# A change to a kernel

A Trainium2 kernel in raw Bass. Each change is traced through the code before it is run; then its result is given, and at the end why.

## The inputs

From the reference program:

~~~python
kernel_name = 'mk_dlrm_tower_d1_rec_r8_303dd6'
~~~

The reference program's inputs, by name, type and shape:

~~~text
dense_ctx: float32 [1024, 16]
ids: int32 [1024, 32]
tbl_0: float32 [12500, 64]
tbl_1: float32 [125000, 64]
tbl_2: float32 [1000, 64]
tbl_3: float32 [12500, 64]
tbl_4: float32 [12500, 64]
tbl_5: float32 [125000, 64]
tbl_6: float32 [12500, 64]
tbl_7: float32 [125000, 64]
tbl_8: float32 [1000, 64]
tbl_9: float32 [1000, 64]
tbl_10: float32 [1000, 64]
tbl_11: float32 [1000, 64]
tbl_12: float32 [1250, 64]
tbl_13: float32 [1000, 64]
tbl_14: float32 [1250, 64]
tbl_15: float32 [12500, 64]
tbl_16: float32 [1250, 64]
tbl_17: float32 [1000, 64]
tbl_18: float32 [12500, 64]
tbl_19: float32 [1250, 64]
tbl_20: float32 [12500, 64]
tbl_21: float32 [12500, 64]
tbl_22: float32 [1250, 64]
tbl_23: float32 [1000, 64]
tbl_24: float32 [1250, 64]
tbl_25: float32 [1250, 64]
tbl_26: float32 [1000, 64]
tbl_27: float32 [1000, 64]
tbl_28: float32 [1000, 64]
tbl_29: float32 [1000, 64]
tbl_30: float32 [1000, 64]
tbl_31: float32 [1000, 64]
W_top1: float32 [512, 512]
b_top1: float32 [512]
W_top2: float32 [512, 256]
b_top2: float32 [256]
W_top3: float32 [256, 1]
L0_rec_kernel: float32 [64, 496, 64]
~~~

## The kernel

This version passes the check below.

~~~python
from contextlib import ExitStack
from dataclasses import dataclass
import numpy as np
import concourse.bass as bass
from concourse import mybir
F32 = mybir.dt.float32
I32 = mybir.dt.int32
ALU = mybir.AluOpType
ACT = mybir.ActivationFunctionType
AX_X = mybir.AxisListType.X
P = 128
FIELDS = 32
EMBED = 64
BATCH = 1024
DENSE = 16
HID1, HID2 = 512, 256
TILES = BATCH // P
PAIRS = FIELDS * (FIELDS - 1) // 2
HALVES = 2
SLOTS = 8
BANK = SLOTS * EMBED
GROUPS = 4
GROUP = FIELDS // GROUPS
GROUP_PAIRS = GROUP // 2
@dataclass(frozen=True)
class Work:
    lower: tuple
    upper: tuple
    products: tuple
    slots: int = SLOTS
    def pieces(self):
        both = [(0, *p) for p in self.lower], [(1, *p) for p in self.upper]
        return [p for k in range(2) for side in both for p in side[k:k + 1]]
def full(m, c):
    return Work(((m, 0, SLOTS),), ((m, 0, SLOTS),), ((0, SLOTS, SLOTS * c, SLOTS * c),))
def own_first(g):
    m, f = GROUP_PAIRS * g, GROUP * g
    return Work(((m + 1, 0, 3), (m + 2, 3, 4)), ((m + 1, 0, 2), (m + 2, 2, 5)),
                ((0, 2, f, f), (2, 1, f + 3, f + 4), (3, 4, f, f)), 7)
def own_last(g):
    m, f = GROUP_PAIRS * g, GROUP * g
    return Work(((m, 0, 1), (m + 3, 1, 6)), ((m + 3, 0, 7),), ((0, 1, f + 1, f + 6), (1, 6, f, f)), 7)
def plan_blocks():
    def fulls(m):
        return [full(m, c) for c in range(m // GROUP_PAIRS)]
    blocks = [
        own_first(0), own_last(0), *fulls(4), *fulls(5), *fulls(6), own_first(1), *fulls(7), own_last(1),
        *fulls(8), *fulls(9), *fulls(10), own_first(2), *fulls(11), own_last(2),
        *fulls(12), *fulls(13), *fulls(14), own_first(3), *fulls(15)[:2], own_last(3), *fulls(15)[2:]]
    order = "SSSTTSSSTSSTTTST" "TSTSSSTTTSTSTTST"
    plan = list(zip(blocks, [kind == "T" for kind in order], strict=True))
    assert all(len(b.products) == 1 for b, turned in plan if turned)
    return plan
PLAN = plan_blocks()
BLOCKS = [b for b, _ in PLAN]
TURNED = [t for _, t in PLAN]
NB = len(BLOCKS)
NT = sum(TURNED)
NS = NB - NT
K_AT = [EMBED * sum(b.slots for b in BLOCKS[:n]) for n in range(NB + 1)]
T_INDEX = [sum(TURNED[:n]) for n in range(NB)]
S_INDEX = [n - T_INDEX[n] for n in range(NB)]
TURNED_AT = [n for n in range(NB) if TURNED[n]]
FIRST_PARTS = [(0, 4), (4, 6), (6, 8), (8, 10), (10, 12), (12, 14), (14, 16)]
SECOND_PARTS = [(0, 4), (4, 8), (8, 12), (12, 16)]
PARTS = [(0, 8), (8, 12), (12, 16)]
def parts_of(t):
    return (FIRST_PARTS, SECOND_PARTS)[t] if t < 2 else PARTS
def part_of(parts, n):
    return next(p for p, (_, stop) in enumerate(parts) if max(piece[0] for piece in BLOCKS[n].lower) < stop)
LOW = SLOTS // 2
ON_DVE = 4
USLOTS = 3
SRING = 5
TRING = 13
EMBS = 2
GATHER_AT = [
    ("u", 9), ("u", 10), ("u", 12), ("mlp", 2), ("u", 13), ("u", 14), ("u", 15), ("u", 17), ("u", 18), ("mlp", 3),
    ("u", 19), ("u", 21), ("u", 22), ("pick", 0), ("pick", 3), ("u", 24), ("u", 26), ("pick", 4), ("pick", 7),
    ("u", 28), ("u", 29), ("u", 31), ("pick", 10)]
OWN_GATHER_AT = [
    ("u", 0), ("u", 1), ("u", 3), ("pick", 15), ("u", 4), ("u", 5), ("u", 6), ("u", 8), ("mlp", 0)]
FIRST_GATHERS = {10: ("turn", 0), 12: ("u", 0), 14: ("u", 1), 16: ("turn", 1), 18: ("u", 2), 20: ("u", 3),
                 21: ("turn", 2), 22: ("u", 4), 23: ("u", 5), 24: ("u", 6), 25: ("turn", 3), 26: ("u", 7),
                 27: ("u", 8), 28: ("u", 9), 29: ("turn", 4), 30: ("u", 10), 31: ("u", 11)}
SECOND_GATHERS = [
    ("u", 12), ("u", 13), ("u", 14), ("u", 15), ("turn", 5), ("u", 16), ("u", 17), ("u", 18), ("u", 19), ("u", 20),
    ("turn", 6), ("u", 21), ("u", 22), ("u", 24), ("u", 25), ("pick", 1), ("u", 26), ("u", 27), ("pick", 5),
    ("u", 28), ("u", 29), ("u", 30), ("u", 31)]
assert len(GATHER_AT) + len(OWN_GATHER_AT) == FIELDS and len(SECOND_GATHERS) == len(GATHER_AT)
def gather_step(t, f):
    early = f < len(GATHER_AT)
    tile, step = (t - 1, GATHER_AT[f]) if early else (t, OWN_GATHER_AT[f - len(GATHER_AT)])
    return tile, step
def places(n):
    b = BLOCKS[n]
    found = []
    for half, side in enumerate((b.lower, b.upper)):
        with_k = {at + d: 2 * m + half for m, at, w in side for d in range(w)}
        other = {p[0] + d: p[2 + half] + d for p in b.products for d in range(p[1])}
        found += [(half * SLOTS + s, with_k[s], other[s]) for s in range(b.slots)]
    return found
def act_slots(n):
    return [s for s, _, _ in places(n)][:HALVES * BLOCKS[n].slots - ON_DVE]
ACT_COLUMN = [sum(len(act_slots(k)) for k in range(n) if not TURNED[k]) for n in range(NB)]
ON_ACT = sum(len(act_slots(n)) for n in range(NB) if not TURNED[n])
STRAIGHT = ON_ACT + NS * ON_DVE
S_CHUNKS = (STRAIGHT + DENSE) // P
T_CHUNKS = NT * HALVES * SLOTS // P
CHUNKS = S_CHUNKS + T_CHUNKS
QUAD = 32
PICK = T_CHUNKS * P
assert (STRAIGHT + DENSE) % P == 0 and (NT * HALVES * SLOTS) % P == 0 and CHUNKS == 4
def sum_place(b, half, d):
    return d % T_CHUNKS, QUAD * (half * HALVES + d // T_CHUNKS), b
def pair_row(i, j):
    i, j = min(i, j), max(i, j)
    return i * (2 * FIELDS - i - 1) // 2 + j - i - 1
def w1_rows():
    rows = [None] * (T_CHUNKS * P)
    for n in range(NB):
        if TURNED[n]:
            for s, j, i in places(n):
                chunk, quad, place = sum_place(T_INDEX[n], s // SLOTS, s % SLOTS // 2)
                rows[chunk * P + quad + 2 * place + s % 2] = pair_row(i, j)
    straight = [n for n in range(NB) if not TURNED[n]]
    rows += [pair_row(i, j) for n in straight for s, i, j in places(n) if s in act_slots(n)]
    rows += [pair_row(i, j) for n in straight for s, i, j in places(n) if s not in act_slots(n)]
    return rows + list(range(PAIRS, PAIRS + DENSE))
K_PER_LOAD = 2
K_WITH_PART = [4, 6, 8, 10, 12, 14, 16]
FIRST_TURN_AT = {0: 0, 2: 1, 4: 2, 7: 3, 10: 4, 16: 5, 21: 6}
EARLY_TURN_AT = 27
FIRST_EARLY_TURN_AT = 28
SECOND_TURN_AT = {0: 1, 5: 2, 12: 3}
TURN_AT = {3: 1, 12: 2}
def own_turns(t):
    return SECOND_TURN_AT if t == 1 else TURN_AT
def early_turn(t, n):
    return t + 1 < TILES and n == (EARLY_TURN_AT if t else FIRST_EARLY_TURN_AT)
def slot_uses():
    uses = []
    for t in range(TILES):
        for n in range(NB):
            if t == 0 and n in FIRST_TURN_AT:
                uses.append(("turn", 0, FIRST_TURN_AT[n]))
            uses.append(("u", t, n))
            if t > 0 and n in own_turns(t):
                uses.append(("turn", t, own_turns(t)[n]))
            if early_turn(t, n):
                uses.append(("turn", t + 1, 0))
    return uses
SLOT_USE = {use: at for at, use in enumerate(slot_uses())}
def used(t, n):
    return SLOT_USE["u", t, n] + 1
def turned(t, n):
    return SLOT_USE["turn", t, part_of(parts_of(t), n)] + 1
assert all(turned(t, n) < used(t, n) for t in range(TILES) for n in range(NB))
PORTION = NT // 4
LATE_SPREAD_AT, HIDDEN1_AT, LATE_HIDDEN1_AT, HIDDEN2_AT, SUMS_AT, LATE_SUMS_AT, SPREAD_AT = 3, 8, 12, 18, 23, 27, 31
LAST_SPREAD_AT = 29
PICKS_AT = [SUMS_AT, LATE_SUMS_AT, SPREAD_AT, LATE_SPREAD_AT]
MLP_STEPS_AT = [HIDDEN1_AT, HIDDEN1_AT, LATE_HIDDEN1_AT, HIDDEN2_AT]
STEPS = 3
LOGIT = CHUNKS - 1
def build(nc, ids, tables, k_pairs, dense, w1, b1, w2, b2, w3, ident, pick, out):
    with ExitStack() as ctx:
        def sb(name, shape, dt=F32):
            return ctx.enter_context(nc.sbuf_tensor(name, shape, dt))
        def sem(name):
            return ctx.enter_context(nc.semaphore(name))
        k_sb = sb("k_sb", [P, K_AT[NB]])
        emb = [sb(f"emb{u}", [P, FIELDS * EMBED]) for u in range(EMBS)]
        emb_t = [sb(f"emb_t{u}", [P, FIELDS // 2, P]) for u in range(2)]
        prod_s = [sb(f"prod_s{s}", [P, HALVES * BANK]) for s in range(SRING)]
        prod_t = [sb(f"prod_t{s}", [P, HALVES * BANK]) for s in range(TRING)]
        h0 = [sb(f"h0_{t}", [P, STRAIGHT + DENSE]) for t in range(TILES)]
        h0_t = sb("h0_t", [P, CHUNKS, P])
        h1_t = sb("h1_t", [P, 4, P])
        h2_t = sb("h2_t", [P, 2, P])
        y_row = sb("y_row", [1, BATCH])
        w1_sb = sb("w1_sb", [P, 4, HID1])
        w2_sb = sb("w2_sb", [P, 4, HID2])
        w3_sb = sb("w3_sb", [P, 2])
        b1_sb = sb("b1_sb", [P, 4])
        b2_sb = sb("b2_sb", [P, 2])
        id_sb = sb("id_sb", [P, P])
        pick_sb = sb("pick_sb", [P, 62])
        ids_sb = sb("ids_sb", [P, TILES, FIELDS], I32)
        u_ps = [ctx.enter_context(nc.psum_tensor(f"u_ps{s}", [P, HALVES * BANK], F32)) for s in range(USLOTS)]
        side_ps = ctx.enter_context(nc.psum_tensor("side_ps", [P, 4, P], F32))
        acc_ps = ctx.enter_context(nc.psum_tensor("acc_ps", [P, 2, 2 * P], F32))
        first_ids_loaded = sem("first_ids_loaded")
        ids_loaded = sem("ids_loaded")
        id_loaded = sem("id_loaded")
        pick_loaded = sem("pick_loaded")
        weights_loaded = sem("weights_loaded")
        dense_loaded = sem("dense_loaded")
        first_gathered = [sem(f"first_gathered{p}") for p in range(len(FIRST_PARTS))]
        second_gathered = [sem(f"second_gathered{p}") for p in range(len(SECOND_PARTS))]
        gathered = [[sem(f"gathered{b}_{p}") for p in range(len(PARTS))] for b in range(EMBS)]
        k_loaded = [sem(f"k_loaded{c}") for c in range(K_WITH_PART[-1])]
        slot_filled = sem("slot_filled")
        slot_emptied = sem("slot_emptied")
        summed_v = sem("summed_v")
        summed_a = sem("summed_a")
        acc_copied = sem("acc_copied")
        picked = sem("picked")
        mlp_mm = sem("mlp_mm")
        mlp_step = sem("mlp_step")
        logit_mm = sem("logit_mm")
        side_copied = sem("side_copied")
        last_turned = sem("last_turned")
        last_copied = sem("last_copied")
        last_h1_mm = sem("last_h1_mm")
        last_h1_a = sem("last_h1_a")
        last_h1_v = sem("last_h1_v")
        last_h2_mm = sem("last_h2_mm")
        last_h2_a = sem("last_h2_a")
        last_h2_v = sem("last_h2_v")
        y_copied = sem("y_copied")
        stored = sem("stored")
        last = TILES - 1
        h1_ps = [u_ps[SLOT_USE["u", last, n] % USLOTS][:, half * BANK:half * BANK + P]
                 for n in (NB - 3, NB - 2) for half in range(2)]
        h2_ps = [u_ps[SLOT_USE["u", last, NB - 1] % USLOTS][:, half * BANK:half * BANK + P] for half in range(2)]
        spread_ps = acc_ps[:, (last + 1) % 2].rearrange("p (c b) -> p c b", c=S_CHUNKS)
        block = ctx.enter_context(nc.Block())
        @block.gpsimd
        def _(pool):
            pool.wait_ge(first_ids_loaded, 16)
            for t in range(TILES):
                if t == 1:
                    pool.wait_ge(ids_loaded, 16)
                for f in range(FIELDS):
                    part = next(p for p, (_, stop) in enumerate(parts_of(t)) if f < 2 * stop)
                    arrived = (first_gathered, second_gathered)[t][part] if t < 2 else gathered[t % EMBS][part]
                    if t == 0 and f in FIRST_GATHERS or t == 1 and f < len(SECOND_GATHERS):
                        kind, at = SECOND_GATHERS[f] if t else FIRST_GATHERS[f]
                        if kind == "pick":
                            pool.wait_ge(picked, at + 1)
                        else:
                            pool.wait_ge(slot_emptied, SLOT_USE[kind, 0, at] + 1)
                    elif t > 0:
                        tile, (kind, at) = gather_step(t, f)
                        if kind == "u":
                            pool.wait_ge(slot_filled, used(tile, at))
                        elif kind == "pick":
                            of = tile - 1 if at >= 3 * PORTION else tile
                            pool.wait_ge(picked, of * NT + at + 1)
                        else:
                            pool.wait_ge(mlp_step, (tile - 1) * len(MLP_STEPS_AT) + at + 1)
                    nc.gpsimd.indirect_dma_start(
                        emb[t % EMBS][:, f * EMBED:(f + 1) * EMBED], None, tables[f],
                        bass.IndirectOffsetOnAxis(ap=ids_sb[:, t, f:f + 1], axis=0),
                    ).then_inc(arrived, 16)
        @block.sync
        def _(sp):
            by_tile = ids.rearrange("(t p) f -> p t f", p=P)
            sp.dma_start(ids_sb[:, 0], by_tile[:, 0]).then_inc(first_ids_loaded, 16)
            sp.dma_start(id_sb[:], ident).then_inc(id_loaded, 16)
            sp.dma_start(ids_sb[:, 1:], by_tile[:, 1:]).then_inc(ids_loaded, 16)
            c = 0
            for p, stop in enumerate(K_WITH_PART):
                while c < stop:
                    if c == 1 or (c > 1 and c == K_WITH_PART[p - 1]):
                        first, last = FIRST_PARTS[p]
                        sp.wait_ge(first_gathered[p], 16 * 2 * (last - first))
                    cols = slice(K_AT[c * K_PER_LOAD], K_AT[min((c + 1) * K_PER_LOAD, NB)])
                    sp.dma_start(k_sb[:, cols], k_pairs[:, cols]).then_inc(k_loaded[c], 16)
                    c += 1
            sp.dma_start(pick_sb[:], pick).then_inc(pick_loaded, 16)
            for t in range(TILES):
                sp.dma_start(h0[t][:, STRAIGHT:], dense[bass.ts(t, P), :]).then_inc(dense_loaded, 16)
            sp.dma_start(w1_sb[:], w1.rearrange("(c p) n -> p c n", p=P)).then_inc(weights_loaded, 16)
            sp.dma_start(w2_sb[:], w2.rearrange("(c p) n -> p c n", p=P)).then_inc(weights_loaded, 16)
            sp.dma_start(w3_sb[:], w3).then_inc(weights_loaded, 16)
            sp.dma_start(b1_sb[:], b1).then_inc(weights_loaded, 16)
            sp.dma_start(b2_sb[:], b2).then_inc(weights_loaded, 16)
            for t in range(TILES):
                sp.wait_ge(y_copied, t + 1)
                sp.dma_start(out[:, bass.ts(t, P)], y_row[:, bass.ts(t, P)]).then_inc(stored, 16)
            sp.wait_ge(stored, 16 * TILES)
        @block.scalar
        def _(act):
            def sum_block(t, n):
                act.wait_ge(slot_emptied, used(t, n))
                product = prod_s[(t * NS + S_INDEX[n]) % SRING]
                for at, s in enumerate(act_slots(n)):
                    slot = product[:, s * EMBED:(s + 1) * EMBED]
                    column = ACT_COLUMN[n] + at
                    done = nc.scalar.activation(slot, slot, ACT.Copy, accum_out=acc_ps[:, t % 2, column:column + 1])
                done.then_inc(summed_a, 1)
            def copy_acc(t):
                act.wait_ge(summed_a, (t + 1) * NS)
                nc.scalar.activation(h0[t][:, :ON_ACT], acc_ps[:, t % 2, :ON_ACT], ACT.Copy).then_inc(acc_copied, 1)
            def copy_spread(t):
                act.wait_ge(mlp_mm, 3 * t + 1)
                nc.scalar.activation(h0_t[:], side_ps[:], ACT.Copy).then_inc(side_copied, 1)
            def hidden1(t):
                act.wait_ge(mlp_mm, 3 * t + 2)
                for m in range(4):
                    done = nc.scalar.activation(h1_t[:, m], side_ps[:, m], ACT.Relu, bias=b1_sb[:, m:m + 1])
                done.then_inc(side_copied, 1)
            def hidden2(t):
                act.wait_ge(mlp_mm, 3 * t + 3)
                for m in range(2):
                    done = nc.scalar.activation(h2_t[:, m], side_ps[:, m], ACT.Relu, bias=b2_sb[:, m:m + 1])
                done.then_inc(side_copied, 1)
            def copy_logit(t):
                act.wait_ge(logit_mm, t + 1)
                if t + 1 < TILES:
                    act.wait_ge(picked, (t + 1) * NT + PORTION)
                nc.scalar.activation(y_row[:, bass.ts(t, P)], side_ps[0:1, LOGIT], ACT.Copy).then_inc(y_copied, 1)
            for t in range(TILES):
                if t == 1:
                    act.wait_ge(weights_loaded, 80)
                for n in range(NB):
                    if t > 0 and n == SUMS_AT:
                        copy_logit(t - 1)
                    if not TURNED[n]:
                        sum_block(t, n)
                    if t > 0 and n == 0:
                        copy_acc(t - 1)
                    if t > 0 and n == LATE_SPREAD_AT:
                        copy_spread(t - 1)
                    if t > 0 and n == LATE_HIDDEN1_AT:
                        hidden1(t - 1)
                    if t > 0 and n == HIDDEN2_AT:
                        hidden2(t - 1)
            copy_acc(last)
            act.wait_ge(last_turned, 1)
            nc.scalar.activation(h0_t[:, T_CHUNKS:], spread_ps, ACT.Copy).then_inc(last_copied, 1)
            act.wait_ge(picked, TILES * NT)
            nc.scalar.activation(h0_t[:, :T_CHUNKS], side_ps[:, :T_CHUNKS], ACT.Copy).then_inc(last_copied, 1)
            for m in (0, 2):
                act.wait_ge(last_h1_mm, m + 1)
                nc.scalar.activation(h1_t[:, m], h1_ps[m], ACT.Relu, bias=b1_sb[:, m:m + 1]).then_inc(last_h1_a, 1)
            act.wait_ge(last_h2_mm, 1)
            nc.scalar.activation(h2_t[:, 0], h2_ps[0], ACT.Relu, bias=b2_sb[:, 0:1]).then_inc(last_h2_a, 1)
            copy_logit(last)
        @block.vector
        def _(dve):
            def copy_turned(t, part):
                at = SLOT_USE["turn", t, part]
                dve.wait_ge(slot_filled, at + 1)
                first, last = parts_of(t)[part]
                turned_half = u_ps[at % USLOTS][:].rearrange("p (h m b) -> p m h b", h=HALVES, b=P // 2)
                nc.vector.tensor_copy(emb_t[t % 2][:, first:last, :].rearrange("p m (h b) -> p m h b", h=HALVES),
                                      turned_half[:, :last - first]).then_inc(slot_emptied, 1)
            def multiply(t, n):
                at = SLOT_USE["u", t, n]
                dve.wait_ge(slot_filled, at + 1)
                u = u_ps[at % USLOTS][:].rearrange("p (h x) -> p h x", h=HALVES)
                if TURNED[n]:
                    at = t * NT + T_INDEX[n]
                    if at >= TRING:
                        dve.wait_ge(picked, at - TRING + 1)
                    (_, _, i0, _), = BLOCKS[n].products
                    low = emb_t[t % 2][:, i0 // 2:i0 // 2 + LOW, :].rearrange("p k b -> p (k b)")
                    done = nc.vector.tensor_tensor(
                        prod_t[at % TRING][:].rearrange("p (h x) -> p h x", h=HALVES), u,
                        low.unsqueeze(1).to_broadcast([P, HALVES, BANK]), ALU.mult)
                else:
                    at = t * NS + S_INDEX[n]
                    if at >= SRING:
                        dve.wait_ge(summed_a, at - SRING + 1)
                        dve.wait_ge(summed_v, at - SRING + 1)
                    product = prod_s[at % SRING][:].rearrange("p (h x) -> p h x", h=HALVES)
                    by_field = emb[t % EMBS][:].rearrange("p (f e) -> p f e", e=EMBED)
                    for s, w, lower, upper in BLOCKS[n].products:
                        cols = slice(s * EMBED, (s + w) * EMBED)
                        if lower == upper:
                            low = emb[t % EMBS][:, lower * EMBED:(lower + w) * EMBED]
                            low = low.unsqueeze(1).to_broadcast([P, HALVES, w * EMBED])
                        else:
                            low = by_field[:, lower:upper + 1:upper - lower]
                        done = nc.vector.tensor_tensor(product[:, :, cols], u[:, :, cols], low, ALU.mult)
                done.then_inc(slot_emptied, 1)
            def sum_block(t, n):
                dve.wait_ge(slot_emptied, used(t, n))
                product = prod_s[(t * NS + S_INDEX[n]) % SRING]
                stop = (SLOTS + BLOCKS[n].slots) * EMBED
                cols = slice(stop - ON_DVE * EMBED, stop)
                column = ON_ACT + S_INDEX[n] * ON_DVE
                nc.vector.tensor_reduce(h0[t][:, column:column + ON_DVE],
                                        product[:, cols].rearrange("p (n e) -> p n e", e=EMBED), AX_X, ALU.add,
                                        ).then_inc(summed_v, 1)
            for t in range(TILES):
                for n in range(NB):
                    if t == 0 and n in FIRST_TURN_AT:
                        copy_turned(0, FIRST_TURN_AT[n])
                    multiply(t, n)
                    if t > 0 and n in own_turns(t):
                        copy_turned(t, own_turns(t)[n])
                    if early_turn(t, n):
                        copy_turned(t + 1, 0)
                    if n > 0 and not TURNED[n - 1]:
                        sum_block(t, n - 1)
                if not TURNED[NB - 1]:
                    sum_block(t, NB - 1)
            dve.wait_ge(weights_loaded, 80)
            for m in (1, 3):
                dve.wait_ge(last_h1_mm, m + 1)
                nc.vector.tensor_scalar(h1_t[:, m], h1_ps[m], b1_sb[:, m:m + 1], 0.0, ALU.add, ALU.max,
                                        ).then_inc(last_h1_v, 1)
            dve.wait_ge(last_h2_mm, 2)
            nc.vector.tensor_scalar(h2_t[:, 1], h2_ps[1], b2_sb[:, 1:2], 0.0, ALU.add, ALU.max).then_inc(last_h2_v, 1)
        @block.tensor
        def _(pe):
            def slot_free(at):
                if at >= USLOTS:
                    pe.wait_ge(slot_emptied, at - USLOTS + 1)
                return u_ps[at % USLOTS]
            def turn_part(t, part):
                first, stop = parts_of(t)[part]
                if t < 2:
                    pe.wait_ge((first_gathered, second_gathered)[t][part], 16 * 2 * (stop - first))
                else:
                    pe.wait_ge(gathered[t % EMBS][part], 16 * 2 * (stop - first) * (t // EMBS))
                u = slot_free(SLOT_USE["turn", t, part])
                for m in range(first, stop):
                    for half in range(HALVES):
                        rows = slice(half * P // 2, (half + 1) * P // 2)
                        at = half * BANK + (m - first) * P // 2
                        done = nc.tensor.transpose(u[:, at:at + P // 2],
                                                   emb[t % EMBS][rows, 2 * m * EMBED:(2 * m + 2) * EMBED],
                                                   id_sb[rows, rows])
                done.then_inc(slot_filled, 1)
            def block_u(t, n):
                pe.wait_ge(slot_emptied, turned(t, n))
                u = slot_free(SLOT_USE["u", t, n])
                if t == 0:
                    pe.wait_ge(k_loaded[n // K_PER_LOAD], 16)
                if TURNED[n]:
                    (m, _, _), = BLOCKS[n].lower
                    for d in range(LOW):
                        for half in range(HALVES):
                            rows = slice(half * EMBED, (half + 1) * EMBED)
                            done = nc.tensor.matmul(
                                u[:, half * BANK + d * P:half * BANK + (d + 1) * P],
                                k_sb[rows, K_AT[n] + d * P:K_AT[n] + (d + 1) * P],
                                emb_t[t % 2][rows, m], start=True, stop=True)
                else:
                    for half, m, s, w in BLOCKS[n].pieces():
                        rows = slice(half * EMBED, (half + 1) * EMBED)
                        done = nc.tensor.matmul(
                            u[:, half * BANK + s * EMBED:half * BANK + (s + w) * EMBED], emb_t[t % 2][rows, m],
                            k_sb[rows, K_AT[n] + s * EMBED:K_AT[n] + (s + w) * EMBED], start=True, stop=True)
                done.then_inc(slot_filled, 1)
            def pick_sums(t, first, stop):
                for b in range(first, stop):
                    at = t * NT + b
                    pe.wait_ge(slot_emptied, used(t, TURNED_AT[b]))
                    for half in range(HALVES):
                        for d in range(0, LOW, T_CHUNKS):
                            _, quad, place = sum_place(b, half, d)
                            cols = slice(half * BANK + d * P, half * BANK + d * P + PICK)
                            done = nc.tensor.matmul(
                                side_ps[quad:quad + QUAD, :T_CHUNKS].rearrange("p c b -> p (c b)"),
                                pick_sb[:, 30 - 2 * place:62 - 2 * place], prod_t[at % TRING][:, cols],
                                start=(b == 0), stop=(b == NT - 1))
                    done.then_inc(picked, 1)
            def sums(t):
                if t > 0:
                    logit(t - 1)
                pick_sums(t, 0, PORTION)
            def late_sums(t):
                if t > 0:
                    pe.wait_ge(y_copied, t)
                pick_sums(t, PORTION, 2 * PORTION)
            def late_spread(t):
                pick_sums(t, 3 * PORTION, NT)
                spread_straight(t, side_ps[:, T_CHUNKS:]).then_inc(mlp_mm, 1)
            def spread_straight(t, to):
                pe.wait_ge(summed_v, (t + 1) * NS)
                pe.wait_ge(acc_copied, t + 1)
                for c in range(S_CHUNKS):
                    done = nc.tensor.transpose(to[:, c], h0[t][:, c * P:(c + 1) * P], id_sb[:])
                return done
            def hidden1(t, portion):
                if portion == 0:
                    pe.wait_ge(side_copied, STEPS * t + 1)
                for m in range(2 * portion, 2 * portion + 2):
                    for c in range(4):
                        done = nc.tensor.matmul(side_ps[:, m], w1_sb[:, c, m * P:(m + 1) * P], h0_t[:, c],
                                                start=(c == 0), stop=(c == 3))
                    if m == 3:
                        done.then_inc(mlp_mm, 1)
                    else:
                        done.then_inc(mlp_step, 1)
            def hidden2(t):
                pe.wait_ge(side_copied, STEPS * t + 2)
                for m in range(2):
                    for c in range(4):
                        done = nc.tensor.matmul(side_ps[:, m], w2_sb[:, c, m * P:(m + 1) * P], h1_t[:, c],
                                                start=(c == 0), stop=(c == 3))
                    if m == 1:
                        done.then_inc(mlp_mm, 1)
                    else:
                        done.then_inc(mlp_step, 1)
            def logit(t):
                pe.wait_ge(side_copied, STEPS * t + 3)
                logit_sums().then_inc(logit_mm, 1)
            def logit_sums():
                for c in range(2):
                    done = nc.tensor.matmul(side_ps[0:1, LOGIT], w3_sb[:, c:c + 1], h2_t[:, c],
                                            start=(c == 0), stop=(c == 1))
                return done
            def last_hidden1(c):
                pe.wait_ge(slot_emptied, used(last, NB - 2))
                for m in range(4):
                    done = nc.tensor.matmul(h1_ps[m], w1_sb[:, c, m * P:(m + 1) * P], h0_t[:, c],
                                            start=(c == T_CHUNKS), stop=(c == T_CHUNKS - 1))
                    if c == T_CHUNKS - 1:
                        done.then_inc(last_h1_mm, 1)
            def last_hidden2():
                pe.wait_ge(slot_emptied, used(last, NB - 1))
                for c in range(4):
                    if c % 2 == 0:
                        pe.wait_ge(last_h1_a, c // 2 + 1)
                    else:
                        pe.wait_ge(last_h1_v, c // 2 + 1)
                    for m in range(2):
                        done = nc.tensor.matmul(h2_ps[m], w2_sb[:, c, m * P:(m + 1) * P], h1_t[:, c],
                                                start=(c == 0), stop=(c == 3))
                        if c == 3:
                            done.then_inc(last_h2_mm, 1)
            pe.wait_ge(id_loaded, 16)
            for t in range(TILES):
                if t == 1:
                    pe.wait_ge(weights_loaded, 80)
                    pe.wait_ge(dense_loaded, 16 * TILES)
                for n in range(NB):
                    if t == 0 and n in FIRST_TURN_AT:
                        turn_part(0, FIRST_TURN_AT[n])
                    block_u(t, n)
                    if t > 0:
                        if n == LATE_SPREAD_AT:
                            late_spread(t - 1)
                        if n == HIDDEN1_AT:
                            hidden1(t - 1, 0)
                        if n == LATE_HIDDEN1_AT:
                            hidden1(t - 1, 1)
                        if n == HIDDEN2_AT:
                            hidden2(t - 1)
                        if n in own_turns(t):
                            turn_part(t, own_turns(t)[n])
                    if n == SUMS_AT:
                        if t == 0:
                            pe.wait_ge(pick_loaded, 16)
                        sums(t)
                    if n == LATE_SUMS_AT:
                        late_sums(t)
                    if early_turn(t, n):
                        turn_part(t + 1, 0)
                    if n == (SPREAD_AT if t + 1 < TILES else LAST_SPREAD_AT):
                        pick_sums(t, 2 * PORTION, 3 * PORTION)
            pick_sums(last, 3 * PORTION, NT - 1)
            spread_straight(last, spread_ps).then_inc(last_turned, 1)
            pick_sums(last, NT - 1, NT)
            pe.wait_ge(last_copied, 1)
            for c in range(T_CHUNKS, CHUNKS):
                last_hidden1(c)
            pe.wait_ge(last_copied, 2)
            for c in range(T_CHUNKS):
                last_hidden1(c)
            last_hidden2()
            pe.wait_ge(last_h2_a, 1)
            pe.wait_ge(last_h2_v, 1)
            logit_sums().then_inc(logit_mm, 1)
def by_partition(v):
    return np.ascontiguousarray(np.asarray(v).reshape(-1, P).T)
def k_by_block(k):
    blocks = np.empty((HALVES * EMBED, K_AT[NB]), k.dtype)
    for n in range(NB):
        for s, with_k, other in places(n):
            pair = k[:, pair_row(with_k, other)]
            half, at = s // SLOTS, K_AT[n] + s % SLOTS * EMBED
            blocks[half * EMBED:(half + 1) * EMBED, at:at + EMBED] = pair if with_k > other else pair.T
    return blocks
def kernel(**inputs):
    import concourse.bacc as bacc
    from concourse.bass_utils import run_bass_kernel_spmd
    pick = np.zeros((P, 62), np.float32)
    pick[:EMBED, 30] = 1
    pick[EMBED:, 31] = 1
    arrays = {
        "ids": np.asarray(inputs["ids"]),
        "k_pairs": np.ascontiguousarray(k_by_block(np.asarray(inputs["L0_rec_kernel"]))),
        "dense": np.asarray(inputs["dense_ctx"]),
        "w1": np.asarray(inputs["W_top1"])[w1_rows()],
        "b1": by_partition(inputs["b_top1"]),
        "w2": np.asarray(inputs["W_top2"]),
        "b2": by_partition(inputs["b_top2"]),
        "w3": by_partition(inputs["W_top3"]),
        "ident": np.eye(P, dtype=np.float32),
        "pick": pick,
    }
    for f in range(FIELDS):
        arrays[f"tbl_{f}"] = np.asarray(inputs[f"tbl_{f}"])
    nc = bacc.Bacc("TRN2", target_bir_lowering=False, num_devices=1)
    ap = {n: nc.dram_tensor(n, a.shape, mybir.dt.from_np(a.dtype), kind="ExternalInput").ap()
          for n, a in arrays.items()}
    out = nc.dram_tensor("out", (1, BATCH), F32, kind="ExternalOutput").ap()
    build(nc, ap["ids"], [ap[f"tbl_{f}"] for f in range(FIELDS)], ap["k_pairs"], ap["dense"],
          ap["w1"], ap["b1"], ap["w2"], ap["b2"], ap["w3"], ap["ident"], ap["pick"], out)
    r = run_bass_kernel_spmd(nc, [arrays], core_ids=[0])
    return r.results[0]["out"].reshape(BATCH, 1)
~~~

## The check

Each version is built for the chip and then run in the instruction-level simulator with its race detector on. The run must end, and the outputs must be finite and agree with the reference within bounds. A version can fail by a data race, a semaphore race, a deadlock, NaN or inf, wrong values, a read of memory that it has not written, or a refusal by the build. The simulator fills memory that was never written with NaN and refuses most reads of bytes that still belong to an earlier tile.

## Change 1, to the kernel above

~~~diff
--- before.py
+++ after.py
@@ -75,11 +75,11 @@
 TRING = 13
 EMBS = 2
 GATHER_AT = [
-    ("u", 9), ("u", 10), ("u", 12), ("mlp", 2), ("u", 13), ("u", 14), ("u", 15), ("u", 17), ("u", 18), ("mlp", 3),
+    ("u", 9), ("u", 10), ("u", 12), ("u", 12), ("u", 13), ("u", 14), ("u", 15), ("u", 17), ("u", 18), ("u", 18),
     ("u", 19), ("u", 21), ("u", 22), ("pick", 0), ("pick", 3), ("u", 24), ("u", 26), ("pick", 4), ("pick", 7),
     ("u", 28), ("u", 29), ("u", 31), ("pick", 10)]
 OWN_GATHER_AT = [
-    ("u", 0), ("u", 1), ("u", 3), ("pick", 15), ("u", 4), ("u", 5), ("u", 6), ("u", 8), ("mlp", 0)]
+    ("u", 0), ("u", 1), ("u", 3), ("pick", 15), ("u", 4), ("u", 5), ("u", 6), ("u", 8), ("u", 8)]
 FIRST_GATHERS = {10: ("turn", 0), 12: ("u", 0), 14: ("u", 1), 16: ("turn", 1), 18: ("u", 2), 20: ("u", 3),
                  21: ("turn", 2), 22: ("u", 4), 23: ("u", 5), 24: ("u", 6), 25: ("turn", 3), 26: ("u", 7),
                  27: ("u", 8), 28: ("u", 9), 29: ("turn", 4), 30: ("u", 10), 31: ("u", 11)}
@@ -150,19 +150,32 @@
             if early_turn(t, n):
                 uses.append(("turn", t + 1, 0))
     return uses
-SLOT_USE = {use: at for at, use in enumerate(slot_uses())}
+SLOT_USES = slot_uses()
+SLOT_USE = {use: at for at, use in enumerate(SLOT_USES)}
+COPY_EARLY_AT = 27
+def on_act(kind, t, part):
+    return kind == "turn" and t > 1 and part == 0
+EMPTIED = {}
+for use in SLOT_USES:
+    EMPTIED[use] = 1 + sum(on_act(*other) == on_act(*use) for other in EMPTIED)
+def filled(kind, t, at):
+    return SLOT_USE[kind, t, at] + 1
 def used(t, n):
-    return SLOT_USE["u", t, n] + 1
-def turned(t, n):
-    return SLOT_USE["turn", t, part_of(parts_of(t), n)] + 1
-assert all(turned(t, n) < used(t, n) for t in range(TILES) for n in range(NB))
-PORTION = NT // 4
-LATE_SPREAD_AT, HIDDEN1_AT, LATE_HIDDEN1_AT, HIDDEN2_AT, SUMS_AT, LATE_SUMS_AT, SPREAD_AT = 3, 8, 12, 18, 23, 27, 31
-LAST_SPREAD_AT = 29
-PICKS_AT = [SUMS_AT, LATE_SUMS_AT, SPREAD_AT, LATE_SPREAD_AT]
-MLP_STEPS_AT = [HIDDEN1_AT, HIDDEN1_AT, LATE_HIDDEN1_AT, HIDDEN2_AT]
+    return EMPTIED["u", t, n]
+def turn_of(t, n):
+    return "turn", t, part_of(parts_of(t), n)
+assert all(SLOT_USE[turn_of(t, n)] < SLOT_USE["u", t, n] for t in range(TILES) for n in range(NB))
+LATE_SPREAD_AT, SPREAD_COPY_AT = 3, 3
+PORTIONS = {23: (0, 4), 27: (4, 8), 31: (8, 12)}
+LAST_PORTIONS = {23: (0, 4), 27: (4, 8), 29: (8, 12)}
+SUMS_AT = min(PORTIONS)
+LATE = max(stop for _, stop in PORTIONS.values())
+LOGIT_COPY_AT = 24
+HIDDEN1 = {6: (0, 0), 8: (0, 1), 10: (1, 0), 12: (1, 1)}
+HIDDEN2 = {17: 0, 19: 1}
+HIDDEN1_COPY_AT, HIDDEN2_COPY_AT = 13, 20
 STEPS = 3
-LOGIT = CHUNKS - 1
+LOGIT = 3
 def build(nc, ids, tables, k_pairs, dense, w1, b1, w2, b2, w3, ident, pick, out):
     with ExitStack() as ctx:
         def sb(name, shape, dt=F32):
@@ -189,7 +202,8 @@
         ids_sb = sb("ids_sb", [P, TILES, FIELDS], I32)
         u_ps = [ctx.enter_context(nc.psum_tensor(f"u_ps{s}", [P, HALVES * BANK], F32)) for s in range(USLOTS)]
         side_ps = ctx.enter_context(nc.psum_tensor("side_ps", [P, 4, P], F32))
-        acc_ps = ctx.enter_context(nc.psum_tensor("acc_ps", [P, 2, 2 * P], F32))
+        hidden_ps = ctx.enter_context(nc.psum_tensor("hidden_ps", [P, 4, P], F32))
+        mlp_ps = [side_ps, hidden_ps]
         first_ids_loaded = sem("first_ids_loaded")
         ids_loaded = sem("ids_loaded")
         id_loaded = sem("id_loaded")
@@ -202,12 +216,11 @@
         k_loaded = [sem(f"k_loaded{c}") for c in range(K_WITH_PART[-1])]
         slot_filled = sem("slot_filled")
         slot_emptied = sem("slot_emptied")
+        emb_turned = sem("emb_turned")
         summed_v = sem("summed_v")
         summed_a = sem("summed_a")
-        acc_copied = sem("acc_copied")
         picked = sem("picked")
         mlp_mm = sem("mlp_mm")
-        mlp_step = sem("mlp_step")
         logit_mm = sem("logit_mm")
         side_copied = sem("side_copied")
         last_turned = sem("last_turned")
@@ -224,7 +237,7 @@
         h1_ps = [u_ps[SLOT_USE["u", last, n] % USLOTS][:, half * BANK:half * BANK + P]
                  for n in (NB - 3, NB - 2) for half in range(2)]
         h2_ps = [u_ps[SLOT_USE["u", last, NB - 1] % USLOTS][:, half * BANK:half * BANK + P] for half in range(2)]
-        spread_ps = acc_ps[:, (last + 1) % 2].rearrange("p (c b) -> p c b", c=S_CHUNKS)
+        spread_ps = hidden_ps[:, :S_CHUNKS]
         block = ctx.enter_context(nc.Block())
         @block.gpsimd
         def _(pool):
@@ -240,16 +253,13 @@
                         if kind == "pick":
                             pool.wait_ge(picked, at + 1)
                         else:
-                            pool.wait_ge(slot_emptied, SLOT_USE[kind, 0, at] + 1)
+                            pool.wait_ge(slot_emptied, EMPTIED[kind, 0, at])
                     elif t > 0:
                         tile, (kind, at) = gather_step(t, f)
                         if kind == "u":
-                            pool.wait_ge(slot_filled, used(tile, at))
-                        elif kind == "pick":
-                            of = tile - 1 if at >= 3 * PORTION else tile
-                            pool.wait_ge(picked, of * NT + at + 1)
+                            pool.wait_ge(slot_filled, filled("u", tile, at))
                         else:
-                            pool.wait_ge(mlp_step, (tile - 1) * len(MLP_STEPS_AT) + at + 1)
+                            pool.wait_ge(picked, (tile - 1 if at >= LATE else tile) * NT + at + 1)
                     nc.gpsimd.indirect_dma_start(
                         emb[t % EMBS][:, f * EMBED:(f + 1) * EMBED], None, tables[f],
                         bass.IndirectOffsetOnAxis(ap=ids_sb[:, t, f:f + 1], axis=0),
@@ -289,46 +299,47 @@
                 for at, s in enumerate(act_slots(n)):
                     slot = product[:, s * EMBED:(s + 1) * EMBED]
                     column = ACT_COLUMN[n] + at
-                    done = nc.scalar.activation(slot, slot, ACT.Copy, accum_out=acc_ps[:, t % 2, column:column + 1])
+                    done = nc.scalar.activation(slot, slot, ACT.Copy, accum_out=h0[t][:, column:column + 1])
                 done.then_inc(summed_a, 1)
-            def copy_acc(t):
-                act.wait_ge(summed_a, (t + 1) * NS)
-                nc.scalar.activation(h0[t][:, :ON_ACT], acc_ps[:, t % 2, :ON_ACT], ACT.Copy).then_inc(acc_copied, 1)
+            def copy_turned(t, part):
+                act.wait_ge(slot_filled, filled("turn", t, part))
+                first, last = parts_of(t)[part]
+                at = SLOT_USE["turn", t, part]
+                turned_half = u_ps[at % USLOTS][:].rearrange("p (h m b) -> p m h b", h=HALVES, b=P // 2)
+                nc.scalar.activation(emb_t[t % 2][:, first:last, :].rearrange("p m (h b) -> p m h b", h=HALVES),
+                                     turned_half[:, :last - first], ACT.Copy).then_inc(emb_turned, 1)
             def copy_spread(t):
                 act.wait_ge(mlp_mm, 3 * t + 1)
                 nc.scalar.activation(h0_t[:], side_ps[:], ACT.Copy).then_inc(side_copied, 1)
             def hidden1(t):
                 act.wait_ge(mlp_mm, 3 * t + 2)
                 for m in range(4):
-                    done = nc.scalar.activation(h1_t[:, m], side_ps[:, m], ACT.Relu, bias=b1_sb[:, m:m + 1])
+                    done = nc.scalar.activation(h1_t[:, m], mlp_ps[m // 2][:, m % 2], ACT.Relu, bias=b1_sb[:, m:m + 1])
                 done.then_inc(side_copied, 1)
             def hidden2(t):
                 act.wait_ge(mlp_mm, 3 * t + 3)
                 for m in range(2):
-                    done = nc.scalar.activation(h2_t[:, m], side_ps[:, m], ACT.Relu, bias=b2_sb[:, m:m + 1])
+                    done = nc.scalar.activation(h2_t[:, m], mlp_ps[m][:, 0], ACT.Relu, bias=b2_sb[:, m:m + 1])
                 done.then_inc(side_copied, 1)
             def copy_logit(t):
                 act.wait_ge(logit_mm, t + 1)
-                if t + 1 < TILES:
-                    act.wait_ge(picked, (t + 1) * NT + PORTION)
-                nc.scalar.activation(y_row[:, bass.ts(t, P)], side_ps[0:1, LOGIT], ACT.Copy).then_inc(y_copied, 1)
+                nc.scalar.activation(y_row[:, bass.ts(t, P)], hidden_ps[0:1, LOGIT], ACT.Copy).then_inc(y_copied, 1)
             for t in range(TILES):
                 if t == 1:
                     act.wait_ge(weights_loaded, 80)
                 for n in range(NB):
-                    if t > 0 and n == SUMS_AT:
+                    if t > 0 and n == LOGIT_COPY_AT:
                         copy_logit(t - 1)
                     if not TURNED[n]:
                         sum_block(t, n)
-                    if t > 0 and n == 0:
-                        copy_acc(t - 1)
-                    if t > 0 and n == LATE_SPREAD_AT:
+                    if 0 < t < last and n == COPY_EARLY_AT:
+                        copy_turned(t + 1, 0)
+                    if t > 0 and n == SPREAD_COPY_AT:
                         copy_spread(t - 1)
-                    if t > 0 and n == LATE_HIDDEN1_AT:
+                    if t > 0 and n == HIDDEN1_COPY_AT:
                         hidden1(t - 1)
-                    if t > 0 and n == HIDDEN2_AT:
+                    if t > 0 and n == HIDDEN2_COPY_AT:
                         hidden2(t - 1)
-            copy_acc(last)
             act.wait_ge(last_turned, 1)
             nc.scalar.activation(h0_t[:, T_CHUNKS:], spread_ps, ACT.Copy).then_inc(last_copied, 1)
             act.wait_ge(picked, TILES * NT)
@@ -343,14 +354,14 @@
         def _(dve):
             def copy_turned(t, part):
                 at = SLOT_USE["turn", t, part]
-                dve.wait_ge(slot_filled, at + 1)
+                dve.wait_ge(slot_filled, filled("turn", t, part))
                 first, last = parts_of(t)[part]
                 turned_half = u_ps[at % USLOTS][:].rearrange("p (h m b) -> p m h b", h=HALVES, b=P // 2)
                 nc.vector.tensor_copy(emb_t[t % 2][:, first:last, :].rearrange("p m (h b) -> p m h b", h=HALVES),
                                       turned_half[:, :last - first]).then_inc(slot_emptied, 1)
             def multiply(t, n):
                 at = SLOT_USE["u", t, n]
-                dve.wait_ge(slot_filled, at + 1)
+                dve.wait_ge(slot_filled, filled("u", t, n))
                 u = u_ps[at % USLOTS][:].rearrange("p (h x) -> p h x", h=HALVES)
                 if TURNED[n]:
                     at = t * NT + T_INDEX[n]
@@ -393,7 +404,7 @@
                     multiply(t, n)
                     if t > 0 and n in own_turns(t):
                         copy_turned(t, own_turns(t)[n])
-                    if early_turn(t, n):
+                    if early_turn(t, n) and not on_act("turn", t + 1, 0):
                         copy_turned(t + 1, 0)
                     if n > 0 and not TURNED[n - 1]:
                         sum_block(t, n - 1)
@@ -408,9 +419,11 @@
             nc.vector.tensor_scalar(h2_t[:, 1], h2_ps[1], b2_sb[:, 1:2], 0.0, ALU.add, ALU.max).then_inc(last_h2_v, 1)
         @block.tensor
         def _(pe):
+            def emptied(use):
+                pe.wait_ge(emb_turned if on_act(*use) else slot_emptied, EMPTIED[use])
             def slot_free(at):
                 if at >= USLOTS:
-                    pe.wait_ge(slot_emptied, at - USLOTS + 1)
+                    emptied(SLOT_USES[at - USLOTS])
                 return u_ps[at % USLOTS]
             def turn_part(t, part):
                 first, stop = parts_of(t)[part]
@@ -428,7 +441,7 @@
                                                    id_sb[rows, rows])
                 done.then_inc(slot_filled, 1)
             def block_u(t, n):
-                pe.wait_ge(slot_emptied, turned(t, n))
+                emptied(turn_of(t, n))
                 u = slot_free(SLOT_USE["u", t, n])
                 if t == 0:
                     pe.wait_ge(k_loaded[n // K_PER_LOAD], 16)
@@ -461,50 +474,43 @@
                                 pick_sb[:, 30 - 2 * place:62 - 2 * place], prod_t[at % TRING][:, cols],
                                 start=(b == 0), stop=(b == NT - 1))
                     done.then_inc(picked, 1)
-            def sums(t):
-                if t > 0:
+            def sums(t, first, stop):
+                if first == 0 and t > 0:
                     logit(t - 1)
-                pick_sums(t, 0, PORTION)
-            def late_sums(t):
-                if t > 0:
-                    pe.wait_ge(y_copied, t)
-                pick_sums(t, PORTION, 2 * PORTION)
+                pick_sums(t, first, stop)
             def late_spread(t):
-                pick_sums(t, 3 * PORTION, NT)
+                pick_sums(t, LATE, NT)
                 spread_straight(t, side_ps[:, T_CHUNKS:]).then_inc(mlp_mm, 1)
             def spread_straight(t, to):
                 pe.wait_ge(summed_v, (t + 1) * NS)
-                pe.wait_ge(acc_copied, t + 1)
+                pe.wait_ge(summed_a, (t + 1) * NS)
                 for c in range(S_CHUNKS):
                     done = nc.tensor.transpose(to[:, c], h0[t][:, c * P:(c + 1) * P], id_sb[:])
                 return done
-            def hidden1(t, portion):
-                if portion == 0:
-                    pe.wait_ge(side_copied, STEPS * t + 1)
-                for m in range(2 * portion, 2 * portion + 2):
-                    for c in range(4):
-                        done = nc.tensor.matmul(side_ps[:, m], w1_sb[:, c, m * P:(m + 1) * P], h0_t[:, c],
-                                                start=(c == 0), stop=(c == 3))
-                    if m == 3:
-                        done.then_inc(mlp_mm, 1)
-                    else:
-                        done.then_inc(mlp_step, 1)
-            def hidden2(t):
+            def layer(to, weights, x, phase, m0, m1):
+                for c in range(4):
+                    for half, m in enumerate((m1, m0) if phase else (m0, m1)):
+                        rows = slice(half * P // 2, (half + 1) * P // 2)
+                        done = nc.tensor.matmul(to[m], weights[rows, c, m * P:(m + 1) * P], x[rows, c],
+                                                start=(phase == 0 and c == 0), stop=(phase == 1 and c == 3))
+                return done
+            def hidden1(t, pair, phase):
+                pe.wait_ge(side_copied, STEPS * t + 1)
+                to = [mlp_ps[m // 2][:, m % 2] for m in range(4)]
+                done = layer(to, w1_sb, h0_t, phase, pair, pair + 2)
+                if pair == 1 and phase == 1:
+                    done.then_inc(mlp_mm, 1)
+            def hidden2(t, phase):
                 pe.wait_ge(side_copied, STEPS * t + 2)
-                for m in range(2):
-                    for c in range(4):
-                        done = nc.tensor.matmul(side_ps[:, m], w2_sb[:, c, m * P:(m + 1) * P], h1_t[:, c],
-                                                start=(c == 0), stop=(c == 3))
-                    if m == 1:
-                        done.then_inc(mlp_mm, 1)
-                    else:
-                        done.then_inc(mlp_step, 1)
+                done = layer([mlp_ps[m][:, 0] for m in range(2)], w2_sb, h1_t, phase, 0, 1)
+                if phase == 1:
+                    done.then_inc(mlp_mm, 1)
             def logit(t):
                 pe.wait_ge(side_copied, STEPS * t + 3)
                 logit_sums().then_inc(logit_mm, 1)
             def logit_sums():
                 for c in range(2):
-                    done = nc.tensor.matmul(side_ps[0:1, LOGIT], w3_sb[:, c:c + 1], h2_t[:, c],
+                    done = nc.tensor.matmul(hidden_ps[0:1, LOGIT], w3_sb[:, c:c + 1], h2_t[:, c],
                                             start=(c == 0), stop=(c == 1))
                 return done
             def last_hidden1(c):
@@ -538,25 +544,21 @@
                     if t > 0:
                         if n == LATE_SPREAD_AT:
                             late_spread(t - 1)
-                        if n == HIDDEN1_AT:
-                            hidden1(t - 1, 0)
-                        if n == LATE_HIDDEN1_AT:
-                            hidden1(t - 1, 1)
-                        if n == HIDDEN2_AT:
-                            hidden2(t - 1)
+                        if n in HIDDEN1:
+                            hidden1(t - 1, *HIDDEN1[n])
+                        if n in HIDDEN2:
+                            hidden2(t - 1, HIDDEN2[n])
                         if n in own_turns(t):
                             turn_part(t, own_turns(t)[n])
-                    if n == SUMS_AT:
-                        if t == 0:
+                    portions = PORTIONS if t < last else LAST_PORTIONS
+                    if n in portions:
+                        if t == 0 and n == SUMS_AT:
                             pe.wait_ge(pick_loaded, 16)
-                        sums(t)
-                    if n == LATE_SUMS_AT:
-                        late_sums(t)
+                        sums(t, *portions[n])
                     if early_turn(t, n):
                         turn_part(t + 1, 0)
-                    if n == (SPREAD_AT if t + 1 < TILES else LAST_SPREAD_AT):
-                        pick_sums(t, 2 * PORTION, 3 * PORTION)
-            pick_sums(last, 3 * PORTION, NT - 1)
+            pick_sums(last, LATE, NT - 1)
+            pe.wait_ge(y_copied, last)
             spread_straight(last, spread_ps).then_inc(last_turned, 1)
             pick_sums(last, NT - 1, NT)
             pe.wait_ge(last_copied, 1)
~~~

### Trace

**1. Hunks.**
- GATHER_AT and OWN_GATHER_AT: "mlp" gates become "u" gates.
- SLOT_USES, EMPTIED, on_act, filled, used, turn_of: part 0 of turns for t > 1 gets its own count.
- Schedule constants: PORTIONS, HIDDEN1, HIDDEN2, copy places, LOGIT = 3.
- PSUM: acc_ps goes, hidden_ps comes; spread_ps moves to hidden_ps[:, :2].
- Semaphores: emb_turned added; acc_copied and mlp_step removed.
- Pool: new wait values.
- ScalarE: accum_out goes to h0[t]; copy_turned added; copy_acc and the picked wait in copy_logit removed.
- VectorE: skips the early turn for t + 1 > 1.
- TensorE: emptied(); sums merged; layer() in 64-row halves and two phases; logit to hidden_ps; y_copied wait at the tail.

**2. PSUM space and names.** Each u_ps is 1024 fp32, 4 KiB, two banks; three make 6. side_ps and hidden_ps are 2 KiB each: 8 banks of 8, as before. PORTION, turned, PICKS_AT and acc_copied have no remaining user. `last` in `0 < t < last` is build's 7; `first, last = parts_of(t)[part]` is local to the nested copy_turned.

**3. Do the counts in EMPTIED match the increments?** `EMPTIED[use] = 1 + sum(on_act(*other) == on_act(*use) ...)` counts earlier uses of the same engine. VectorE runs u, own turn, early turn in slot_uses() order and skips exactly `on_act("turn", t + 1, 0)`. ScalarE copies turn(t+1, 0) for t = 1..6, so parts 0 of tiles 2..7, emb_turned 1..6. For tile 1 the early turn (n = 28 of tile 0) stays on VectorE, and on_act is false for t = 1. Before turn(2, 0) every EMPTIED is SLOT_USE + 1, so Pool's first gates keep their values. The counts agree.

**4. Slot reuse.** In tile 1, turn(2, 0) follows u27 at use X; u28 is X+1, u29 X+2, u30 X+3. `emptied(SLOT_USES[at - USLOTS])` makes u30 wait for emb_turned 1, and u31 for slot_emptied of u28. Each wait names the exact previous holder of the slot. ScalarE's read begins after `slot_filled >= filled("turn", 2, 0)`. No TensorE write meets it in those two banks.

**5. Can VectorE read emb_t before ScalarE has written it?** Multiply of a turned block reads `emb_t[t % 2][:, i0 // 2: ...+4]`, with no wait on emb_turned. For m in 8..11, TensorE waits only for part 1, yet low may lie in part 0. But block_u(t, 0) is a part 0 block and waited `emb_turned` earlier on TensorE's stream, and multiply waits slot_filled of a later block. The chain ScalarE, TensorE, VectorE orders it.

The other direction: turn(t+1, 0) overwrites the emb_t buffer of tile t-1. ScalarE stands after sum_block(t, 27), which waited `slot_emptied >= used(t, 27)`; VectorE and TensorE have both left tile t-1. Closed.

**6. Operands of the new ScalarE copy.** Output is [128, 8, 2, 64] fp32 in SBUF; input has the same shape in PSUM with steps 64, 512 and 1, three free dims. It reads two banks in one instruction, which the Trainium skill's advanced-details page allows on trn2. Bounds: 8*64 = 512 columns per half. Legal.

**7. accum_out into h0[t].** Columns 0..ON_ACT-1 of h0[t] belong to ScalarE, the next NS*4 to VectorE, the last 16 to the dense DMA: disjoint. h0 has one tensor per tile, so nothing is reused. acc_ps held two tiles alternately and was never cleared, so the output replaces rather than adds. Reader: spread_straight waits `summed_v` and `summed_a` at (t+1)*16, NS being 16, and dense_loaded was awaited at t = 1. The removed copy_acc takes its acc_copied wait with it, and summed_a takes its place.

**8. Accumulation in layer().** The Trainium skill's PSUM page warns that a start clears the bits of the whole bank in the written quadrants.
hidden1 at n = 6, pair 0 phase 0: c = 0 starts m = 0 in side_ps from rows 0-63 and m = 2 in hidden_ps from rows 64-127; c = 1..3 add. Phase 1 at n = 8 swaps: rows 0-63 of m = 2, rows 64-127 of m = 0, no start, stop at c = 3. Each output thus gets all 128 rows of four chunks once.
Does anything start in these banks between n = 6 and n = 8? block_u 7 and 8 write u_ps only. The next start in side_ps is pair 1 at n = 10, after pair 0 is complete. hidden2 at 17 and 19 repeats this with m = 0 and 1 in column 0 of the two banks; the turn at n = 12 writes u_ps.

**9. Row tiles in one bank.** The same page says two row tiles writing one bank and quadrant at once collide. Inside a phase rows 0-63 always go to one bank and rows 64-127 to the other. The swap comes at the phase border: hidden_ps last from rows 64-127 at n = 6, next from rows 0-63 at n = 8. Two block_u runs lie between, and matmuls complete in program order by the tensor engine page. Pair 0 ends at n = 8 with rows 64-127 in side_ps; pair 1 begins at n = 10 with rows 0-63 there, again two blocks apart. hidden2 has blocks 18 and 19 between. No overlap is visible.

**10. side_ps and hidden_ps against ScalarE.** hidden1(t) waits side_copied 3t+1, which is copy_spread; on ScalarE's FIFO that stands after copy_logit(t-1), the last reader of hidden_ps. hidden2 waits 3t+2 and logit 3t+3, so both banks are free when picks start at n = 23. copy_logit at n = 24 reads hidden_ps while picks write side_ps: different banks, so the removed picked wait and the y_copied wait in late_sums are not needed.

Picks stay open in side_ps from n = 23 to n = 3 of the next tile; logit no longer writes there, and the spread transposes come after pick 15.

Tail: `pe.wait_ge(y_copied, last)` demands 7, copy_logit(6) at n = 24 of tile 7, before the transposes into hidden_ps. The final logit follows last_copied, so spread_ps has been read.

**11. Deadlock.** mlp_mm gains 3 per tile (n = 3, 12, 19), matching 3t+1, +2, +3. ScalarE waits at 3, 13, 20, 24 for TensorE work at 3, 12, 19, 23; TensorE waits at 6, 17, 23 for copies at 3, 13, 20. At n = 20 ScalarE first needs multiply 20, for which TensorE needs only blocks up to 20. At n = 27 ScalarE (block 27 is S) needs multiply 27, then the turn TensorE issues after block 27 and picks 4 to 7. Each points backward.

Pool: turn(t, 0) needs fields 0..15, gated at latest by ("u", 24) of t-1 and pick 3 at n = 23. Part 1 needs f = 23, gated by u0 of its own tile, against turn at n = 3 (in tile 1 it is part 2, at n = 5). Part 2 at n = 12 (part 3 in tile 1) needs f = 31, gated by u8. pick 15 is met at n = 3.

**12. Gather overwrite.** emb[t % 2] was last read in tile t-2. `slot_filled >= filled("u", t-1, 9)` implies slot_emptied of u6 of tile t-1, past every VectorE read of t-2, and TensorE's turns are earlier still. Later gathers follow in Pool order.

**13. Weighing.** No fault was found. The riskiest new access is VectorE's read of emb_t part 0 written by ScalarE, closed by `emptied(turn_of(t, n))` at block 0 followed by slot_filled. Second is the split accumulation, closed by no other start in its banks between phases. The forecast is a pass; the remaining doubt is row-tile timing at the phase swaps.

Verdict before the run: it passes the check (chance of passing: 88 in 100).

### Result

The version failed with a data race.

~~~text
PsumBankConflict: PSUM bank conflict (core 0): PE WRITE(hidden_ps) and the earlier PE WRITE(hidden_ps) both use PSUM bank 7, partitions 0-31, and nothing orders them: the earlier instruction is PE instruction #333 and engine PE is only synchronized with PE instructions through #323. PSUM collision: two Tensor Engine matmuls from different row tiles (stationary operands at SBUF partitions 64 and 0, tiling mode 64x128) write the same PSUM bank quadrant (partitions 0-127 and 0-127) without ordering. The PE array runs different row tiles of one tiling mode concurrently; on trn2 this is NRT error 1004 (PSUM_COLLISION) at 4 or more fp32 columns per matmul and silently wrong sums at 1-2 columns.
Prior Instruction I-4533 :  PE Matmult out=[dt.float32@hidden_ps_set:[[512, 128], [1, 128]]] in=[dt.float32@h0_t_set+33152:[[512, 64], [1, 128]], dt.float32@w1_sb_set+132864:[[2048, 64], [1, 128]]] start_tensor_calc=False stop_tensor_calc=False tile_size=(64, 128) tile_position=(64, 0) 
Current Instruction I-4550 :  PE Matmult wait:S[side_copied]>=1 out=[dt.float32@hidden_ps_set:[[512, 128], [1, 128]]] in=[dt.float32@h0_t_set:[[512, 64], [1, 128]], dt.float32@w1_sb_set+256:[[2048, 64], [1, 128]]] start_tensor_calc=False stop_tensor_calc=False tile_size=(64, 128) tile_position=(0, 0) 
~~~

## Why change 1 failed

Another version passed the same check. Against the failing version:

~~~diff
--- before.py
+++ after.py
@@ -176,6 +176,7 @@
 HIDDEN1_COPY_AT, HIDDEN2_COPY_AT = 13, 20
 STEPS = 3
 LOGIT = 3
+LAYER_PARTS = 4
 def build(nc, ids, tables, k_pairs, dense, w1, b1, w2, b2, w3, ident, pick, out):
     with ExitStack() as ctx:
         def sb(name, shape, dt=F32):
@@ -221,6 +222,7 @@
         summed_a = sem("summed_a")
         picked = sem("picked")
         mlp_mm = sem("mlp_mm")
+        layer_part = sem("layer_part")
         logit_mm = sem("logit_mm")
         side_copied = sem("side_copied")
         last_turned = sem("last_turned")
@@ -495,16 +497,20 @@
                                                 start=(phase == 0 and c == 0), stop=(phase == 1 and c == 3))
                 return done
             def hidden1(t, pair, phase):
-                pe.wait_ge(side_copied, STEPS * t + 1)
+                part = 2 * pair + phase
+                if part == 0:
+                    pe.wait_ge(side_copied, STEPS * t + 1)
+                else:
+                    pe.wait_ge(layer_part, LAYER_PARTS * t + part)
                 to = [mlp_ps[m // 2][:, m % 2] for m in range(4)]
-                done = layer(to, w1_sb, h0_t, phase, pair, pair + 2)
-                if pair == 1 and phase == 1:
-                    done.then_inc(mlp_mm, 1)
+                layer(to, w1_sb, h0_t, phase, pair, pair + 2).then_inc(mlp_mm if part == 3 else layer_part, 1)
             def hidden2(t, phase):
-                pe.wait_ge(side_copied, STEPS * t + 2)
-                done = layer([mlp_ps[m][:, 0] for m in range(2)], w2_sb, h1_t, phase, 0, 1)
-                if phase == 1:
-                    done.then_inc(mlp_mm, 1)
+                if phase == 0:
+                    pe.wait_ge(side_copied, STEPS * t + 2)
+                else:
+                    pe.wait_ge(layer_part, LAYER_PARTS * (t + 1))
+                layer([mlp_ps[m][:, 0] for m in range(2)], w2_sb, h1_t, phase, 0, 1,
+                      ).then_inc(mlp_mm if phase else layer_part, 1)
             def logit(t):
                 pe.wait_ge(side_copied, STEPS * t + 3)
                 logit_sums().then_inc(logit_mm, 1)
~~~

In `layer()`, `enumerate((m1, m0) if phase else (m0, m1))` swaps which 64-row half feeds which output. Pair 0, phase 0 ends with m = 2, c = 3, rows 64-127, into `hidden_ps` (I-4533, tile_position (64, 0)). Phase 1 begins with m = 2, c = 0, rows 0-63, into the same columns of `hidden_ps` (I-4550, position (0, 0)). These are different row tiles of one mode, writing one bank and all four quadrants.

At phase 1 TensorE waits only `pe.wait_ge(side_copied, STEPS * t + 1)`, which phase 0 had already waited for; it says nothing about phase 0's matmuls. Waits met in between cover TensorE only through #323; the earlier write is #333. The blocks issued between are not a wait on it.

The rule is in the PSUM page as well as in the message: different row tiles may not access one bank at once, and software must synchronise them.

The repair gives each part's last matmul an increment of `layer_part` (`mlp_mm` for the final part of each layer) and makes the next part wait for it. That is a real completion order, so a cure. The page measured error 1004 for such writes at four or more columns, here 128; whether these two, with other blocks between, would overlap on a chip is not run.

The trace in hindsight. Step 9 went wrong. It found the exact pair, "hidden_ps last from rows 64-127 at n = 6, next from rows 0-63 at n = 8", then closed it with "matmuls complete in program order by the tensor engine page". That ordering was taken to replace a wait, and "No overlap is visible" was a timing guess from the blocks in between. The same tensor page says matmuls of different row tiles run concurrently, and the PSUM page asks software to order them. Listing the waits at n = 8 would have shown it: `side_copied` at the value already met at n = 6, `slot_emptied` for u_ps and for emb_t (block 8 needs part 1 or 2, so not `emb_turned`), none for phase 0's matmuls.

The same step let the n = 8 to n = 10 border and hidden2's swap close on the same argument; the passing version waits on `layer_part` at each of these too. Step 8 proved the sums right, which does not bear on this fault. Step 13 named the doubt but ranked it below one already ordered.

To carry over. When matmuls are split over row tiles of one tiling mode and a later one writes a PSUM bank quadrant last written from another row tile, look for a wait that shows the earlier matmul complete or an explicit drain; issue order and matmuls placed between are neither.
